# A change to a kernel

A Trainium2 kernel in Tile for eight cores. Each change is traced through the code before it is run; then its result is given, and at the end why.

## The inputs

From the reference program:

~~~python
kernel_name = 'mk_adaln_d1_jaxref_r8_3ce4e8'
_drawn_inputs = setup_float32
def setup_float32(seed: int=0):
    np.random.seed(seed)
    _w = jnp.asarray
    def _L0_attn_setup():
        import jax, jax.numpy as jnp
        import numpy as np
        B, S, D = (4, 256, 128)
        H = 16
        HD = D // H
        key = jax.random.key(0)
        ks = jax.random.split(key, 5)
        x = jax.random.normal(ks[0], (B, S, D), dtype=jnp.float32)
        w_qkv = jax.random.normal(ks[1], (3 * D, D), dtype=jnp.float32) * (1.0 / np.sqrt(D))
        b_qkv = jax.random.normal(ks[2], (3 * D,), dtype=jnp.float32) * 0.01
        w_out = jax.random.normal(ks[3], (D, D), dtype=jnp.float32) * (1.0 / np.sqrt(D))
        b_out = jax.random.normal(ks[4], (D,), dtype=jnp.float32) * 0.01
        return {'x': x, 'w_qkv': w_qkv, 'b_qkv': b_qkv, 'w_out': w_out, 'b_out': b_out}
    _L0_attn_in = _L0_attn_setup()
    def _L0_ffn_setup():
        import jax, jax.numpy as jnp
        import numpy as np
        import math
        DMODEL = 128
        DFF = 512
        NUM_EXPERTS = 8
        TOPK = 2
        CAP_FACTOR = 1.25
        EPS = 1.1920929e-07
        def _trunc_normal(key, shape, fan_in, scale=1.0):
            std = scale * (1.0 / fan_in) ** 0.5
            return jax.random.truncated_normal(key, -2.0, 2.0, shape, jnp.float32) * std
        key = jax.random.key(0)
        ks = jax.random.split(key, 5)
        return {'x': jax.random.normal(ks[0], (2, 256, DMODEL), jnp.float32), 'router_weight': _trunc_normal(ks[1], (NUM_EXPERTS, DMODEL), DMODEL), 'ff_pre_act_weight': _trunc_normal(ks[2], (NUM_EXPERTS, DFF, DMODEL), DMODEL), 'gate_weight': _trunc_normal(ks[3], (NUM_EXPERTS, DFF, DMODEL), DMODEL), 'ff_post_act_weight': _trunc_normal(ks[4], (NUM_EXPERTS, DMODEL, DFF), DFF)}
    _L0_ffn_in = _L0_ffn_setup()
    _L0_c = _w((lambda *s: np.random.randn(*s).astype(np.float32) * 0.05)(4, 128))
    _L0_wmod = _w((lambda *s: np.random.randn(*s).astype(np.float32) * 0.05)(128, 6 * 128) * 128 ** (-0.5))
    _d = {'L0_attn_x': _L0_attn_in['x'], 'L0_attn_w_qkv': _L0_attn_in['w_qkv'], 'L0_attn_b_qkv': _L0_attn_in['b_qkv'], 'L0_attn_w_out': _L0_attn_in['w_out'], 'L0_attn_b_out': _L0_attn_in['b_out'], 'L0_ffn_router_weight': _L0_ffn_in['router_weight'], 'L0_ffn_ff_pre_act_weight': _L0_ffn_in['ff_pre_act_weight'], 'L0_ffn_gate_weight': _L0_ffn_in['gate_weight'], 'L0_ffn_ff_post_act_weight': _L0_ffn_in['ff_post_act_weight'], 'L0_c': _L0_c, 'L0_wmod': _L0_wmod}
    _x0 = _d['L0_attn_x']
    _d['L0_attn_x'] = jax.random.normal(jax.random.fold_in(jax.random.key(0), 1), (4, 1024, 128), dtype=_x0.dtype)
    del _x0
    return _d
def setup_float32(seed=0):
    import zlib
    import numpy as np
    out = dict(_drawn_inputs(seed))
    spreads = {}
    factors = {'L0_attn_b_qkv': 8.0, 'L0_attn_b_out': 8.0}
    for name, (base, spread) in spreads.items():
        noise = np.random.default_rng([zlib.crc32(name.encode()), seed]).standard_normal(out[name].shape)
        drawn = base * np.exp(spread * noise) if base else spread * noise
        out[name] = jnp.asarray(drawn.astype(out[name].dtype))
    for name, factor in factors.items():
        out[name] = (out[name] * factor).astype(out[name].dtype)
    return out
def setup_inputs():
    return {k: jnp.asarray(v).astype(jnp.bfloat16) for k, v in setup_float32(0).items()}
~~~

## The kernel

This version passes the check below. Parts that the changes do not touch are left out, as marked.

~~~python
import contextlib
import numpy as np
import ml_dtypes
import concourse.bass as bass
import concourse.tile as tile
from concourse import mybir
from concourse.kernels.custom_comms.mesh import tile_mesh_allgather_device
F32 = mybir.dt.float32
BF = mybir.dt.bfloat16
ALU = mybir.AluOpType
ACTF = mybir.ActivationFunctionType
AX = mybir.AxisListType
GROUPS = [list(range(8))]
ALLC = ("core_a", "core_b", "hbm")
NEG = -1.0e30
CAP = 64
def input_shard_spec():
    return {
        "L0_attn_x": (("core_a", "core_b"), None, None),
        "L0_c": (("core_a", "core_b"), None),
        "L0_ffn_ff_pre_act_weight": (ALLC, None, None),
        "L0_ffn_gate_weight": (ALLC, None, None),
        "L0_ffn_ff_post_act_weight": (ALLC, None, None),
    }
def _consts():
    ident = np.eye(128, dtype=np.float32)
    tri = np.triu(np.ones((128, 128), np.float32), 1)
    iota = np.tile(np.arange(1, CAP + 1, dtype=np.float32)[None, :], (128, 1))
# ... lines 29 to 46 left out
def _slow_consts():
# ... lines 48 to 53 left out
    lower = np.tile(np.tril(np.ones((8, 8), np.float32), -1).reshape(1, 64), (128, 1))
# ... lines 55 to 59 left out
        first = np.concatenate([diag, np.zeros((64, 128))], axis=0)
# ... lines 61 to 67 left out
def kernel(tc, ins, outs):
# ... lines 69 to 88 left out
    wd_d = nc.dram_tensor("wscratch", [128, 8, 32], F32)
    with (
        contextlib.ExitStack() as stack,
        tc.tile_pool(name="const", bufs=1) as cp,
        tc.tile_pool(name="work", bufs=2) as wp,
        tc.tile_pool(name="small", bufs=3) as sp,
        tc.tile_pool(name="pp", bufs=4) as ppool,
        tc.tile_pool(name="psS", bufs=2, space=bass.MemoryType.PSUM) as psS,
        tc.tile_pool(name="psG", bufs=1, space=bass.MemoryType.PSUM) as psG,
        tc.tile_pool(name="psY", bufs=1, space=bass.MemoryType.PSUM) as psY,
        tc.tile_pool(name="psM", bufs=1, space=bass.MemoryType.PSUM) as psM,
    ):
        dum = cp.tile([128, 1], F32, name="dum")
        half = cp.tile([128, 1], F32, name="half")
        xt = cp.tile([128, 8, 128], BF, name="xt")
        xn = x_d[0].rearrange("(j t) d -> t j d", t=128)
        cc_ = cp.tile([128, 1], BF, name="ccol")
        wmod = cp.tile([128, 768], BF, name="wmod")
        cs0 = cp.tile([128, 144], BF, name="cs0")
        cs1 = cp.tile([128, 320], BF, name="cs1")
        ident, hm16 = cs0[:, 0:128], cs0[:, 128:144]
        tri, iota1, ones = cs1[:, 0:128], cs1[:, 128:192], cs1[:, 192:320]
        wq_n = cp.tile([128, 3, 128], BF, name="wq_n")
        bq = cp.tile([128, 4], BF, name="bq")
        cper = cp.tile([128, 256], BF, name="cper")
        perm, mk128 = cper[:, 0:128], cper[:, 128:256]
        we_n = cp.tile([128, 3, 512], BF, name="we_n")
        xv2 = x_d[0].rearrange("(m q t) d -> t q m d", t=2, q=128)
        xo = cp.tile([128, 4, 128], BF, name="xo")
        wo_n = cp.tile([128, 128], BF, name="wo_n")
        rw_n = cp.tile([8, 128], BF, name="rw_n")
        V = cp.tile([128, 8, 16, 9], BF, name="V")
        mine = [cp.tile([128, 128], BF, name=f"mine{i}") for i in range(4)]
        every = [cp.tile([128, 8, 128], BF, name=f"every{i}") for i in range(4)]
        wmine = cp.tile([128, 1536], BF, name="wmine")
        wall = cp.tile([128, 8, 1536], BF, name="wall")
        mhalf = half[:]
        ok = cp.tile([128, 4, 40], BF, name="ok")
        stat = cp.tile([128, 16], BF, name="stat")
        statall = cp.tile([128, 8, 16], BF, name="statall")
        flag = cp.tile([128, 1], mybir.dt.int32, name="flag")
        cc = stack.enter_context(tc.collective(replica_groups=GROUPS, shared_outs=[wall[:], statall[:]] + [t[:] for t in every], sems=6))
        wsem, gsem, *osem = cc.sems
        ET = mybir.EngineType
# ... lines 133 to 138 left out
        wz = cp.tile([128, 512], BF, name="wz")
        nc.vector.memset(wz[:], 0.0)
        def warm(k, n=512):
            wt = psS.tile([128, 2, 512], F32, name="warm", tag="S")
            for _ in range(k):
                nc.tensor.matmul(wt[:, 0, 0:n], lhsT=wz[:, 0:128], rhs=wz[:, 0:n], start=True, stop=True, skip_group_check=True)
# ... lines 145 to 169 left out
        st = cp.tile([128, 8, 6], F32, name="st1")
        mv = cp.tile([128, 8, 2], F32, name="mv1")
        rstd = cp.tile([128, 8], F32, name="rstd1")
        ve = cp.tile([128, 8], F32, name="ve1")
        xh = cp.tile([128, 8, 128], BF, name="xh")
        hT = cp.tile([128, 8, 128], BF, name="hT")
        QT = cp.tile([128, 512], BF, name="QT")
        KT = cp.tile([128, 1024], BF, name="KT")
        Qb = cp.tile([128, 4, 16, 128], BF, name="Qb")
        wT = cp.tile([128, 3, 128], BF, name="wT")
        mod = cp.tile([128, 8], F32, name="mod")
        oc = cp.tile([128, 2], F32, name="oc")
        qb = cp.tile([128, 2], F32, name="qb")
        gg = cp.tile([128, 2], F32, name="gg")
        hm = cp.tile([128, 16, 128], BF, name="hm_x")
        def gg_chain():
            sgn = sp.tile([128, 2], F32, name="sgn")
            gv = mod[:, 2:6:3]
            nc.vector.tensor_scalar(sgn[:], gv, 0.0, 2.0, ALU.is_ge, ALU.mult)
            nc.vector.tensor_scalar(sgn[:], sgn[:], -1.0, None, ALU.add)
            nc.vector.tensor_tensor(gg[:], gv, sgn[:], ALU.mult)
            nc.vector.scalar_tensor_tensor(gg[:], gg[:], 0.25, sgn[:], ALU.max, ALU.mult)
        def ln_stats(a, b):
            for j in range(a, b):
                nc.vector.bn_stats(st[:, j], xt[:, j])
            for j in range(a, b):
                nc.vector.bn_aggr(mv[:, j], st[:, j])
            nc.vector.tensor_scalar(ve[:, a:b], mv[:, a:b, 1], 1e-5, None, ALU.add)
            nc.gpsimd.tensor_tensor(rstd[:, a:b], ve[:, a:b], mhalf.to_broadcast([128, b - a]), ALU.pow)
        def ln_xh(a, b):
            for j in range(a, b):
                nc.vector.tensor_scalar(xh[:, j], xt[:, j], mv[:, j, 0:1], rstd[:, j : j + 1], ALU.subtract, ALU.mult)
        def perm_mm(tp, a, b):
            for j in range(a, b):
                nc.tensor.matmul(tp[:, (j - a) * 128 : (j - a + 1) * 128], lhsT=xh[:, j], rhs=perm, start=True, stop=True, skip_group_check=True)
        def q_mm(ps, i):
            nc.tensor.matmul(ps[:, 0:128], lhsT=wT[:, 0], rhs=hT[:, 2 * i : 2 * i + 2, 0:64], start=True, stop=True, skip_group_check=True)
        def qb_mul(eng, i, a, b):
            eng.tensor_tensor(Qb[:, i, a:b], QT[:, i * 128 : (i + 1) * 128].unsqueeze(1).to_broadcast([128, b - a, 128]), hm[:, a:b], ALU.mult)
        def v_evac(eng, ps, a, b):
            o, n = V[:, a:b, :, 0:8], ps.rearrange("p (j h e) -> p j h e", j=b - a, h=16)
            if eng is nc.scalar:
                eng.activation(o, n, ACTF.Copy)
            else:
                eng.tensor_copy(o, n)
        th = sp.tile([128, 1], F32, name="cth")
        nc.scalar.activation(th[:], cc_[:], ACTF.Tanh, scale=0.5)
        ln_stats(0, 2)
        th2 = sp.tile([128, 1], F32, name="cth2")
        nc.vector.tensor_scalar(th2[:], th[:], 0.5, 0.5, ALU.mult, ALU.add)
        sc = sp.tile([128, 1], BF, name="csil")
        nc.vector.tensor_tensor(sc[:], th2[:], cc_[:], ALU.mult)
        modp = psM.tile([128, 512], F32, name="m", tag="m")
        tpw = psG.tile([128, 1024], BF, name="tpw", tag="g")
# ... lines 224 to 237 left out
        Pd = [cp.tile([128, 2, 512], BF, name=f"Pd{n}") for n in range(4)]
        P0 = [cp.tile([128, 2, 512], BF, name=f"P0{n}") for n in range(3)]
# ... lines 240 to 244 left out
        ps0 = psS.tile([128, 1024], F32, name="ps0", tag="S")
        ps1 = psS.tile([128, 1024], F32, name="ps1", tag="S")
# ... lines 247 to 264 left out
        woT = cp.tile([128, 136], BF, name="woT")
        rwT = woT[:, 128:136]
        dgs = cp.tile([128, 128], BF, name="dgs")
        gbb = cp.tile([128, 128], F32, name="gbb")
        rwo = cp.tile([128, 16], BF, name="rwo")
        cst = cp.tile([128, 8], F32, name="cst")
        def prep(a, b, tiles, late):
# ... lines 272 to 276 left out
            ps = psG.tile([128, 512], F32, name="psx", tag="g")
# ... lines 278 to 284 left out
            psv = psG.tile([128, 512], F32, name="psv", tag="p")
# ... lines 286 to 309 left out
        def pool_qb(tiles):
            for i in tiles:
                for z in range(4):
                    qb_mul(nc.gpsimd, i, 4 * z, 4 * z + 4)
                    yield 2, False, False
        def misc_setup():
            wo_s = cp.tile([128, 128], BF, name="wo_s")
            nc.vector.tensor_scalar(wo_s[:], wo_n[:], gg[:, 0:1], None, ALU.mult)
            dg = cp.tile([128, 128], BF, name="dg")
            nc.vector.tensor_scalar(dg[:], ident, gg[:, 1:2], None, ALU.mult)
            bog = sp.tile([128, 2], F32, name="bog")
            nc.vector.tensor_tensor(bog[:, 0:1], bq[:, 3:4], gg[:, 0:1], ALU.mult)
            yield 1, True, False
            tp = psM.tile([128, 1024], BF, name="m", tag="m")
# ... lines 324 to 329 left out
            bcp = psM.tile([128, 512], F32, name="m", tag="m")
# ... lines 331 to 339 left out
        def weights():
            for m in range(3):
                yield 0, True, False
                tp = psM.tile([128, 1024], BF, name="m", tag="m")
                for c in range(4):
                    nc.tensor.transpose(tp[:, c * 128 : (c + 1) * 128], we_n[:, m, c * 128 : (c + 1) * 128], ident)
                yield 1, False, True
                nc.scalar.activation(wmine[:, m * 512 : (m + 1) * 512], tp[:, 0:512], ACTF.Copy)
            yield 1, False, False
            cc.remote_dma_broadcast_einops(wall[:], wmine[:], remote_sem=wsem, repeat="R p f -> S p R f")
            cc.wait_inc(wsem, 16, acquire=[wall[:]], expected_ns=9000)
            yield 1, False, False
# ... lines 352 to 400 left out
        def ydum(k):
            nc.tensor.matmul(ybank[:, 144 : 144 + k], lhsT=wz[:, 0:128], rhs=wz[:, 0:k], start=False, stop=True, skip_group_check=True)
        def emit_qk(u):
            i, pieces = u[0], u[1]
            S = psS.tile([128, 2, 512], F32, name="Sc", tag="S")
# ... lines 406 to 410 left out
            for (bk, col, h, j, qo, w) in pieces:
# ... lines 412 to 416 left out
                )
            return S
        def emit_exp(u, S):
            pt = u[2]
            if pt is None:
                pt = ppool.tile([128, 2, 512], BF, name="Pf")
            nc.scalar.activation(u[3](pt), u[3](S), ACTF.Exp)
            return pt
        def emit_mask(u, pt):
            for (eng, sl, m_) in u[4]:
                eng.tensor_tensor(sl(pt), sl(pt), m_, ALU.mult)
        def emit_pv(u, pt, y, first):
            for (bk, col, h, j, qo, w) in u[1]:
                nc.tensor.matmul(
                    y[:, h, :], lhsT=pt[:, bk, col + w - 128 : col + w], rhs=V[:, j, h, :],
                    start=first, stop=True, skip_group_check=True,
                )
                first = False
        def post(i, y):
            def mt(dt=F32):
                if i == 3:
                    z = psS.tile([128, 1024 if dt == F32 else 2048], dt, name="mS", tag="S")
                    return z
                return psM.tile([128, 512 if dt == F32 else 1024], dt, name="m", tag="m")
            hold = i < 3
            wm = warm
            if i == 3:
                rD = sp.tile([128, 16], F32, name="rD")
                nc.vector.reciprocal(rD[:], y[:, :, 8])
                yn = wp.tile([128, 16, 8], BF, name="yn")
                nc.vector.tensor_tensor(yn[:], y[:, :, 0:8], rD[:].unsqueeze(2).to_broadcast([128, 16, 8]), ALU.mult)
                while any(ln["g"] is misc for ln in lanes):
                    yield 1, False, False
                yield 0, False, False
                tp = mt(BF)
                nc.tensor.transpose(tp[:, 0:128], yn[:].rearrange("p a b -> p (a b)"), ident)
                wm(1)
                yT = wp.tile([128, 128], BF, name="yT")
                nc.vector.tensor_copy(yT[:], tp[:, 0:128])
                yield 1, False, False
# ... lines 457 to 459 left out
                wm(3)
                x1 = wp.tile([128, 128], F32, name="x1")
                nc.vector.tensor_tensor(x1[:], xo[:, i], po[:, 0:128], ALU.add)
                st2 = sp.tile([128, 6], F32, name="st2")
                nc.vector.bn_stats(st2[:], x1[:])
                mv2 = sp.tile([128, 2], F32, name="mv2")
                nc.vector.bn_aggr(mv2[:], st2[:])
                xc = wp.tile([128, 128], BF, name="xc")
                nc.vector.tensor_scalar(xc[:], x1[:], mv2[:, 0:1], None, ALU.subtract)
                ve2 = sp.tile([128, 1], F32, name="ve2")
                nc.vector.tensor_scalar(ve2[:], mv2[:, 1:2], 1e-5, None, ALU.add)
                rs = sp.tile([128, 1], F32, name="rs2")
                nc.gpsimd.tensor_tensor(rs[:], ve2[:], mhalf, ALU.pow)
                tp = mt(BF)
                nc.tensor.transpose(tp[:, 0:128], xc[:], ident)
                wm(1)
                yield 1, False, False
                xcT = wp.tile([128, 128], BF, name="xcT")
                nc.vector.tensor_copy(xcT[:], tp[:, 0:128])
                pl = mt()
                nc.tensor.matmul(pl[:, 0:8], lhsT=xcT[:], rhs=rwo[:, 0:8], start=True, stop=True)
                wm(2)
                xh2 = wp.tile([128, 128], BF, name="xh2")
                lg = sp.tile([128, 8], F32, name="lg3")
                nc.vector.scalar_tensor_tensor(lg[:], pl[:, 0:8], rs[:], cst[:], ALU.mult, ALU.add)
                pl = lg
                m8 = sp.tile([128, 8], F32, name="m8")
                nc.vector.max(m8[:], pl[:, 0:8])
                M = sp.tile([128, 8], BF, name="M")
                nc.vector.tensor_scalar(M[:], pl[:, 0:8], m8[:, 1:2], None, ALU.is_ge)
                nh = sp.tile([128, 1], F32, name="nh")
                nc.vector.tensor_scalar(nh[:], m8[:, 1:2], -0.5, None, ALU.mult)
                E1 = sp.tile([128, 8], F32, name="E1")
# ... lines 493 to 496 left out
                nc.tensor.matmul(pp[:, 0:8], lhsT=tri, rhs=M[:], start=True, stop=True)
                wm(2)
                T = sp.tile([128, 1], F32, name="T")
                nc.scalar.activation(T[:], m8[:, 0:1], ACTF.Tanh, bias=nh[:], scale=0.5)
                pm = sp.tile([128, 8], BF, name="pm")
                nc.vector.scalar_tensor_tensor(pm[:], pp[:, 0:8], 1.0, M[:], ALU.add, ALU.mult)
                P = wp.tile([128, 8, CAP], BF, name="P")
# ... lines 504 to 507 left out
                wm(1)
                w2 = sp.tile([128, 1], F32, name="w2")
                nc.vector.tensor_scalar(w2[:], T[:], -0.5, 0.5, ALU.mult, ALU.add)
                A = sp.tile([128, 8], F32, name="A")
                nc.vector.tensor_scalar(A[:], E1[:], T[:], w2[:], ALU.mult, ALU.add)
                W = sp.tile([128, 8], BF, name="W")
                nc.vector.tensor_tensor(W[:], A[:], M[:], ALU.mult)
                Pw = wp.tile([128, 8, CAP], BF, name="Pw")
                nc.gpsimd.tensor_tensor(Pw[:], P[:], W[:].unsqueeze(2).to_broadcast([128, 8, CAP]), ALU.mult)
                hG = wp.tile([128, 8, CAP], BF, name="hG")
                nc.scalar.activation(hG[:].rearrange("p a b -> p (a b)"), pg[:, 0:512], ACTF.Identity, bias=mod[:, 3:4], scale=oc[:, 1:2])
                PT = wp.tile([128, 4, 128], BF, name="PT")
                def pw_t():
                    tp = psY.tile([128, 1024], BF, name="y")
                    for kk in range(4):
                        nc.tensor.transpose(tp[:, kk * 128 : (kk + 1) * 128], Pw[:, 2 * kk : 2 * kk + 2].rearrange("p a b -> p (a b)"), ident)
                    nc.vector.tensor_copy(PT[:].rearrange("p a b -> p (a b)"), tp[:, 0:512])
                yield 1, False, False
            else:
                rD = sp.tile([128, 16], F32, name="rD")
                nc.vector.reciprocal(rD[:], y[:, :, 8])
                yn = wp.tile([128, 16, 8], BF, name="yn")
                nc.vector.tensor_tensor(yn[:], y[:, :, 0:8], rD[:].unsqueeze(2).to_broadcast([128, 16, 8]), ALU.mult)
                while any(ln["g"] is misc for ln in lanes):
                    yield 1, False, False
                yield 0, hold, False
                tp = mt(BF)
                nc.tensor.transpose(tp[:, 0:128], yn[:].rearrange("p a b -> p (a b)"), ident)
                yield 1, False, hold
                yT = wp.tile([128, 128], BF, name="yT")
                nc.vector.tensor_copy(yT[:], tp[:, 0:128])
                po = mt()
                nc.tensor.matmul(po[:, 0:128], lhsT=ones, rhs=dgs[:], start=True, stop=False)
                nc.tensor.matmul(po[:, 0:128], lhsT=yT[:], rhs=woT[:, 0:128], start=False, stop=True)
                yield 1, False, hold
                x1 = wp.tile([128, 128], F32, name="x1")
                nc.vector.tensor_tensor(x1[:], xo[:, i], po[:, 0:128], ALU.add)
                st2 = sp.tile([128, 6], F32, name="st2")
                nc.vector.bn_stats(st2[:], x1[:])
                mv2 = sp.tile([128, 2], F32, name="mv2")
                nc.vector.bn_aggr(mv2[:], st2[:])
                ve2 = sp.tile([128, 1], F32, name="ve2")
                nc.vector.tensor_scalar(ve2[:], mv2[:, 1:2], 1e-5, None, ALU.add)
                rs = sp.tile([128, 1], F32, name="rs2")
                nc.gpsimd.tensor_tensor(rs[:], ve2[:], mhalf, ALU.pow)
                yield 1, hold, False
                xh2 = wp.tile([128, 128], BF, name="xh2")
                nc.vector.tensor_scalar(xh2[:], x1[:], mv2[:, 0:1], rs[:], ALU.subtract, ALU.mult)
                tp = mt(BF)
                nc.tensor.transpose(tp[:, 0:128], xh2[:], ident)
                yield 1, False, hold
                h2T = wp.tile([128, 128], BF, name="h2T")
                nc.vector.tensor_scalar(h2T[:], tp[:, 0:128], oc[:, 1:2], mod[:, 3:4], ALU.mult, ALU.add)
# ... lines 561 to 563 left out
                m8 = sp.tile([128, 8], F32, name="m8")
                nc.vector.max(m8[:], pl[:, 0:8])
                M = sp.tile([128, 8], BF, name="M")
                nc.vector.tensor_scalar(M[:], pl[:, 0:8], m8[:, 1:2], None, ALU.is_ge)
                nh = sp.tile([128, 1], F32, name="nh")
                nc.vector.tensor_scalar(nh[:], m8[:, 1:2], -0.5, None, ALU.mult)
                E1 = sp.tile([128, 8], F32, name="E1")
# ... lines 571 to 574 left out
                T = sp.tile([128, 1], F32, name="T")
                nc.scalar.activation(T[:], m8[:, 0:1], ACTF.Tanh, bias=nh[:], scale=0.5)
                pm = sp.tile([128, 8], BF, name="pm")
                nc.vector.scalar_tensor_tensor(pm[:], pp[:, 0:8], 1.0, M[:], ALU.add, ALU.mult)
                P = wp.tile([128, 8, CAP], BF, name="P")
# ... lines 580 to 582 left out
                w2 = sp.tile([128, 1], F32, name="w2")
                nc.vector.tensor_scalar(w2[:], T[:], -0.5, 0.5, ALU.mult, ALU.add)
                A = sp.tile([128, 8], F32, name="A")
                nc.vector.tensor_scalar(A[:], E1[:], T[:], w2[:], ALU.mult, ALU.add)
                W = sp.tile([128, 8], BF, name="W")
                nc.vector.tensor_tensor(W[:], A[:], M[:], ALU.mult)
                Pw = wp.tile([128, 8, CAP], BF, name="Pw")
                nc.gpsimd.tensor_tensor(Pw[:], P[:], W[:].unsqueeze(2).to_broadcast([128, 8, CAP]), ALU.mult)
                yield 1, False, hold
                hG = wp.tile([128, 8, CAP], BF, name="hG")
                nc.scalar.activation(hG[:].rearrange("p a b -> p (a b)"), pg[:, 0:512], ACTF.Identity, bias=mod[:, 3:4], scale=oc[:, 1:2])
                tp = mt(BF)
                for kk in range(4):
                    nc.tensor.transpose(tp[:, kk * 128 : (kk + 1) * 128], Pw[:, 2 * kk : 2 * kk + 2].rearrange("p a b -> p (a b)"), ident)
                yield 1, False, hold
                PT = wp.tile([128, 4, 128], BF, name="PT")
                nc.vector.tensor_copy(PT[:].rearrange("p a b -> p (a b)"), tp[:, 0:512])
# ... lines 600 to 602 left out
            nc.gpsimd.tensor_tensor(stat[:, 0:8], stat[:, 0:8], M[:], ALU.add)
            acts = []
            gps = {}
            ts = {}
            def gp_mm(k):
                if i == 3 and k == 2:
                    g_ = psG.tile([128, 512], F32, name="gg_", tag="g")
                    p_ = psG.tile([128, 512], F32, name="gp_", tag="p")
                    gps[k] = (g_[:], p_[:])
                elif i == 3:
                    gt = psS.tile([128, 2, 512], F32, name="gt", tag="S")
                    gps[k] = (gt[:, 0], gt[:, 1])
                else:
                    g_ = psM.tile([128, 512], F32, name="m", tag="m") if k % 2 else psG.tile([128, 512], F32, name="gg_", tag="g")
                    p_ = psG.tile([128, 512], F32, name="gp_", tag="p")
                    gps[k] = (g_[:], p_[:])
                for m in (0, 1):
                    for e in range(2):
                        for c in range(4):
                            o = (c * 2 + e) * CAP
                            nc.tensor.matmul(
                                gps[k][m][:, o : o + CAP],
                                lhsT=wall[:, 2 * k + e, m * 512 + c * 128 : m * 512 + (c + 1) * 128],
                                rhs=hG[:, 2 * k + e], start=True, stop=True, skip_group_check=True,
                            )
            def silu(k):
                t = wp.tile([128, 512], BF, name="tanh")
                a = wp.tile([128, 4, 2, CAP], BF, name=f"a{k}")
                acts.append(a)
                if tail[0]:
                    if i == 2:
                        v = wp.tile([128, 512], BF, name="v")
                        nc.scalar.activation(v[:], gps[k][1], ACTF.Copy)
                        nc.scalar.activation(t[:], gps[k][0], ACTF.Silu)
                        nc.vector.tensor_tensor(a[:].rearrange("p a b c -> p (a b c)"), v[:], t[:], ALU.mult)
                        return
                    nc.scalar.activation(t[:], gps[k][0], ACTF.Silu)
                    nc.vector.tensor_tensor(a[:].rearrange("p a b c -> p (a b c)"), gps[k][1], t[:], ALU.mult)
                    return
                v = wp.tile([128, 512], BF, name="v")
                nc.vector.tensor_scalar(v[:], gps[k][1], 0.5, None, ALU.mult)
                nc.scalar.activation(t[:], gps[k][0], ACTF.Tanh, scale=0.5)
                ts[k] = (t, v)
            def glu(k):
                if k not in ts:
                    return
                t, v = ts[k]
                u = wp.tile([128, 512], BF, name="u")
                nc.vector.scalar_tensor_tensor(u[:], t[:], 1.0, gps[k][0], ALU.add, ALU.mult)
                nc.gpsimd.tensor_tensor(acts[k][:].rearrange("p a b c -> p (a b c)"), v[:], u[:], ALU.mult)
            def pe_mm(k):
                for e in range(2):
                    for c in range(4):
                        nc.tensor.matmul(
                            pe[64 * e : 64 * e + 64, k], lhsT=acts[k][:, c, e],
                            rhs=wall[:, 2 * k + e, 1024 + c * 128 : 1024 + (c + 1) * 128],
                            start=(k == (2 if i == 3 and k >= 2 else 0) and c == 0), stop=(c == 3), skip_group_check=True,
                        )
            if i == 3:
                pw_t()
            gp_mm(0)
            if i == 3:
                gp_mm(1)
                pe_t = psM.tile([128, 512], F32, name="m", tag="m")
                eo = wp.tile([128, 4, 128], BF, name="eo")
                pf = psY.tile([128, 512], F32, name="y")[:]
                def fin(k, pb):
                    nc.vector.tensor_tensor(eo[:, k : k + 2], pb, gbb[:].unsqueeze(1).to_broadcast([128, 2, 128]), ALU.mult)
                    for kk in (k, k + 1):
                        nc.tensor.matmul(pf[:, 0:128], lhsT=PT[:, kk], rhs=eo[:, kk], start=(kk == 0), stop=(kk == 3))
                v4 = lambda t: t[:].rearrange("p (a b) -> p a b", a=4)
                silu(0)
                while len(lanes) > 1:
                    yield 1, False, False
                gp_mm(2)
                pe = v4(pe_t)
                pe_mm(0)
                silu(1)
                pe_mm(1)
                pe_2 = psS.tile([128, 2, 512], F32, name="pe2", tag="S")
                gp_mm(3)
# ... lines 684 to 687 left out
                silu(2)
                fin(0, pe[:, 0:2])
                pe = pe_2[:, 0].rearrange("p (a b) -> p a b", a=4)
                pe_mm(2)
                silu(3)
                pe_mm(3)
                fin(2, pe[:, 2:4])
                nc.vector.tensor_tensor(mine[i][:], pf[:, 0:128], x1[:], ALU.add)
            else:
                ffn[0] += 1
                yield 1, False, hold
                for k in range(4):
                    if k:
                        glu(k - 1)
                    silu(k)
                    if k < 3:
                        gp_mm(k + 1)
                    yield 1, False, hold
                pe_t = psG.tile([128, 512], F32, name="pe", tag="p")
                pe = pe_t[:].rearrange("p (a b) -> p a b", a=4)
                glu(3)
                pe_mm(0)
                pe_mm(1)
                yield 1, False, False
                pe_mm(2)
                pe_mm(3)
                ffn[0] -= 1
            if i < 3:
                if not tail[0]:
                    yield 1, False, False
                eo = wp.tile([128, 4, 128], BF, name="eo")
                nc.scalar.activation(eo[:], pe, ACTF.Copy)
                yield 1, False, False
                if tail[0]:
                    pf = psM.tile([128, 512], F32, name="m", tag="m")[:]
                else:
                    pf = psG.tile([128, 512], F32, name="pf", tag="g")[:]
                for k in range(4):
                    nc.tensor.matmul(pf[:, 0:128], lhsT=PT[:, k], rhs=eo[:, k], start=(k == 0), stop=(k == 3))
                yield 1, False, False
                fg = wp.tile([128, 128], F32, name="fg")
                nc.vector.tensor_tensor(fg[:], pf[:, 0:128], gbb[:], ALU.mult)
                nc.vector.tensor_tensor(mine[i][:], x1[:], fg[:], ALU.add)
                yield 1, False, False
# ... lines 732 to 734 left out
            yield 1, False, False
        lanes = []
        tail = [False]
        clock = [0]
        mlock = [None]
        def run_lanes(final=False):
            for ln in list(lanes):
                while ln in lanes and (final or ln["t"] <= clock[0]):
                    if ln["m"] and mlock[0] not in (None, ln["g"]):
                        break
                    try:
# ... lines 746 to 751 left out
                    except StopIteration:
                        lanes.remove(ln)
                        if mlock[0] is ln["g"]:
                            mlock[0] = None
        def add(g, delay=0, first=False):
            lanes.insert(0 if first else len(lanes), {"g": g, "t": clock[0] + delay, "m": False})
        def drain(g):
            while any(ln["g"] is g for ln in lanes):
                run_lanes()
                clock[0] += 1
# ... lines 762 to 767 left out
        N = len(units)
        S = emit_qk(units[0])
        y = None
        pts = {}
        def pv(n):
            nonlocal y, ybank
            i = units[n][0]
            first = n == 0 or units[n - 1][0] != i
            if first:
                ybank = psY.tile([128, 512], F32, name="y")
                y = ybank[:, 0:144].rearrange("p (a b) -> p a b", b=9)
            emit_pv(units[n], pts.pop(n), y, first)
            if n + 1 == N or units[n + 1][0] != i:
                add(post(i, y), first=i > 0)
        for n, u in enumerate(units):
            if n + 1 < N:
                ni = units[n + 1][0]
                if ni != u[0] and ni in preps:
                    drain(preps[ni])
                Sn = emit_qk(units[n + 1])
# ... lines 788 to 793 left out
            S = Sn
        tail[0] = True
        nc.scalar.activation(dum[:], dum[:], ACTF.Silu)
        pv(N - 1)
        while lanes:
            run_lanes()
            clock[0] += 1
        gt = psS.tile([128, 2, 512], F32, name="gsum", tag="S")
        nc.tensor.matmul(gt[:, 0, 0:128], lhsT=ones, rhs=statall[:].rearrange("p a b -> p (a b)"), start=True, stop=True)
        tot = sp.tile([128, 16], F32, name="tot")
        nc.vector.reduce_sum(tot[:], gt[:, 0, 0:128].rearrange("p (r s) -> p s r", s=16), axis=AX.X)
        tok = sp.tile([128, 12], F32, name="tok")
# ... lines 806 to 813 left out
        def slow():
            with tc.tile_pool(name="slow", bufs=1) as lp, tc.tile_pool(name="slow2", bufs=1) as l2:
                pid2 = nc.sync.partition_id()
                smask = lp.tile([128, 4, 1024], BF, name="smask")
                nc.sync.dma_start(out=smask[:].rearrange("p a b -> p (a b)"), in_=smask_d[bass.ds(pid2 % 2, 1)].squeeze(0))
                myidx = lp.tile([128, 4], F32, name="myidx")
                nc.sync.dma_start(out=myidx[:], in_=idx_d[bass.ds(pid2, 1)].squeeze(0))
                lower = lp.tile([128, 64], F32, name="lower")
                nc.sync.dma_start(out=lower[:], in_=lower_d[:, :])
                order = lp.tile([128, 4096], F32, name="order")
                nc.sync.dma_start(out=order[:], in_=order_d[0:1, :].to_broadcast([128, 4096]))
                yall = lp.tile([128, 64, 9], F32, name="yall")
                x1s = lp.tile([128, 4, 128], F32, name="x1s")
                h2s = lp.tile([128, 4, 128], BF, name="h2s")
                wts = lp.tile([128, 4, 8], F32, name="wts")
                wrk = lp.tile([128, 8, 4], F32, name="wrk")
                Qf = Qb[:].rearrange("p i h q -> p (i h) q")
                with tc.For_i(0, 64, 1) as n:
                    qn = l2.tile([128, 128], BF, name="qn")
                    nc.vector.tensor_copy(qn[:].unsqueeze(1), Qf[:, bass.ds(n, 1), :])
                    vn = l2.tile([128, 8, 9], BF, name="vn")
                    nc.vector.tensor_copy(vn[:].unsqueeze(2), V[:, :, bass.ds(n % 16, 1), :])
                    S = psS.tile([128, 2, 512], F32, name="Sl", tag="S")
                    for j in range(8):
                        nc.tensor.matmul(S[:, j // 4, (j % 4) * 128 : (j % 4 + 1) * 128], lhsT=qn[:], rhs=KT[:, j * 128 : (j + 1) * 128], start=True, stop=True, skip_group_check=True)
                    Sm = l2.tile([128, 1024], F32, name="Sm", tag="b4")
                    nc.vector.tensor_tensor(Sm[:].unsqueeze(1), S[:].rearrange("p a b -> p (a b)").unsqueeze(1), smask[:, bass.ds(n // 16, 1), :], ALU.add)
                    mx = l2.tile([128, 1], F32, name="mx")
                    nc.vector.reduce_max(mx[:], Sm[:], axis=AX.X)
                    nc.vector.tensor_scalar(Sm[:], Sm[:], mx[:], None, ALU.subtract)
                    Pb = l2.tile([128, 1024], BF, name="Pb", tag="b2")
                    nc.scalar.activation(Pb[:], Sm[:], ACTF.Exp)
                    tp = psG.tile([128, 1024], BF, name="tpl", tag="g")
                    for j in range(8):
                        nc.tensor.transpose(tp[:, j * 128 : (j + 1) * 128], Pb[:, j * 128 : (j + 1) * 128], ident)
                    Pt = l2.tile([128, 1024], BF, name="Pt")
                    nc.vector.tensor_copy(Pt[:], tp[:])
                    yp = psM.tile([128, 512], F32, name="m", tag="m")
# ... lines 852 to 854 left out
                with tc.For_i(0, 4, 1) as i:
                    yi = l2.tile([128, 16, 9], F32, name="yi")
                    nc.vector.tensor_copy(yi[:].unsqueeze(1), yall[:].rearrange("p (i h) e -> p i h e", i=4)[:, bass.ds(i, 1)])
                    rD = l2.tile([128, 16], F32, name="rDl")
                    nc.vector.reciprocal(rD[:], yi[:, :, 8])
                    yn = l2.tile([128, 16, 8], BF, name="ynl")
                    nc.vector.tensor_tensor(yn[:], yi[:, :, 0:8], rD[:].unsqueeze(2).to_broadcast([128, 16, 8]), ALU.mult)
                    tp = psG.tile([128, 1024], BF, name="tpl", tag="g")
                    nc.tensor.transpose(tp[:, 0:128], yn[:].rearrange("p a b -> p (a b)"), ident)
                    yT = l2.tile([128, 128], BF, name="yTl")
                    nc.vector.tensor_copy(yT[:], tp[:, 0:128])
                    po = psM.tile([128, 512], F32, name="m", tag="m")
                    nc.tensor.matmul(po[:, 0:128], lhsT=ones, rhs=dgs[:], start=True, stop=False)
                    nc.tensor.matmul(po[:, 0:128], lhsT=yT[:], rhs=woT[:, 0:128], start=False, stop=True)
                    xi = l2.tile([128, 128], F32, name="xi")
                    nc.vector.tensor_tensor(xi[:].unsqueeze(1), xo[:, bass.ds(i, 1), :], po[:, 0:128].unsqueeze(1), ALU.add)
                    nc.vector.tensor_copy(x1s[:, bass.ds(i, 1), :], xi[:].unsqueeze(1))
                    st2 = l2.tile([128, 6], F32, name="st2l")
                    nc.vector.bn_stats(st2[:], xi[:])
                    mv2 = l2.tile([128, 2], F32, name="mv2l")
                    nc.vector.bn_aggr(mv2[:], st2[:])
                    ve2 = l2.tile([128, 1], F32, name="ve2l")
                    nc.vector.tensor_scalar(ve2[:], mv2[:, 1:2], 1e-5, None, ALU.add)
                    rs = l2.tile([128, 1], F32, name="rs2l")
                    nc.gpsimd.tensor_tensor(rs[:], ve2[:], mhalf, ALU.pow)
                    xh2 = l2.tile([128, 128], BF, name="xh2l")
                    nc.vector.tensor_scalar(xh2[:], xi[:], mv2[:, 0:1], rs[:], ALU.subtract, ALU.mult)
                    tp2 = psG.tile([128, 1024], BF, name="tpl", tag="g")
                    nc.tensor.transpose(tp2[:, 0:128], xh2[:], ident)
                    hi = l2.tile([128, 128], BF, name="hi")
                    nc.vector.tensor_scalar(hi[:], tp2[:, 0:128], oc[:, 1:2], mod[:, 3:4], ALU.mult, ALU.add)
                    nc.vector.tensor_copy(h2s[:, bass.ds(i, 1), :], hi[:].unsqueeze(1))
                    pl = psM.tile([128, 512], F32, name="m", tag="m")
                    nc.tensor.matmul(pl[:, 0:8], lhsT=hi[:], rhs=rwT, start=True, stop=True)
                    lg = l2.tile([128, 8], F32, name="lg")
                    nc.vector.tensor_copy(lg[:], pl[:, 0:8])
                    G = l2.tile([128, 8, 8], F32, name="Gt")
                    Q = l2.tile([128, 8, 8], F32, name="Qt")
# ... lines 893 to 898 left out
                    sel = l2.tile([128, 8], F32, name="sel")
                    nc.vector.reduce_sum(sel[:], G[:], axis=AX.X)
                    nc.vector.tensor_scalar(sel[:], sel[:], 2.0, None, ALU.is_lt)
                    mx = l2.tile([128, 1], F32, name="mxr")
                    nc.vector.reduce_max(mx[:], lg[:], axis=AX.X)
                    nc.vector.tensor_scalar(lg[:], lg[:], mx[:], None, ALU.subtract)
                    ex = l2.tile([128, 8], F32, name="exl")
                    nc.scalar.activation(ex[:], lg[:], ACTF.Exp)
                    nc.vector.tensor_tensor(ex[:], ex[:], sel[:], ALU.mult)
                    sm = l2.tile([128, 1], F32, name="smr")
# ... lines 909 to 914 left out
                wev = lp.tile([128, 8, 32], F32, name="wev")
                tile_mesh_allgather_device(tc, wev[:], wrk[:].rearrange("p a b -> p (a b)"), "R p f -> S p R f", replica_groups=GROUPS)
                wv = lp.tile([128, 8, 8, 4], F32, name="wv")
                nc.vector.tensor_copy(wv[:], wev[:].rearrange("p r (e i) -> p e r i", e=8))
                nc.sync.dma_start(out=wd_d[:, :, :], in_=wv[:].rearrange("p e r i -> p e (r i)"))
                kwT = lp.tile([128, 8, 4], F32, name="kwT")
                with tc.For_i(0, 8, 1) as e:
                    wb = lp.tile([128, 128, 32], F32, name="wb")
                    nc.sync.dma_start(out=wb[:].unsqueeze(2), in_=wd_d[:, bass.ds(e, 1), :].unsqueeze(0).to_broadcast([128, 128, 1, 32]))
                    wbf = wb[:].rearrange("p a b -> p (a b)")
                    wc = l2.tile([128, 4], F32, name="wc")
                    nc.vector.tensor_copy(wc[:].unsqueeze(1), wrk[:, bass.ds(e, 1), :])
                    rk = l2.tile([128, 4], F32, name="rk")
                    for i in range(4):
                        gb_ = lp.tile([128, 4096], BF, name="cgb", tag="big")
# ... lines 930 to 934 left out
                kw = lp.tile([128, 4, 8], F32, name="kw")
                nc.vector.tensor_tensor(kw[:], kwT[:].rearrange("p e i -> p i e"), wts[:], ALU.mult)
                ks = lp.tile([128, 4], F32, name="ks")
# ... lines 938 to 941 left out
                acc = lp.tile([128, 4, 128], F32, name="accl")
                nc.vector.memset(acc[:], 0.0)
                with tc.For_i(0, 32, 1) as n:
                    i_, e_ = bass.ds(n // 8, 1), bass.ds(n % 8, 1)
                    wn = l2.tile([128, 2048], BF, name="wn", tag="b4")
                    nc.vector.tensor_copy(wn[:, 0:1536].unsqueeze(1), wall[:, e_, :])
                    hn = l2.tile([128, 128], BF, name="hn")
                    nc.vector.tensor_copy(hn[:].unsqueeze(1), h2s[:, i_, :])
                    kn = l2.tile([128, 1], F32, name="kn")
                    nc.vector.tensor_copy(kn[:].unsqueeze(1), kw[:].rearrange("p i e -> p (i e)")[:, bass.ds(n, 1)].unsqueeze(2))
                    g_ = psG.tile([128, 512], F32, name="gg_", tag="g")
                    p_ = psG.tile([128, 512], F32, name="gp_", tag="p")
# ... lines 954 to 956 left out
                    t = l2.tile([128, 512], F32, name="tl", tag="b2")
# ... lines 958 to 960 left out
                    a = l2.tile([128, 512], BF, name="al")
                    nc.vector.tensor_tensor(a[:], t[:], p_[:], ALU.mult)
                    po = psM.tile([128, 512], F32, name="m", tag="m")
# ... lines 964 to 967 left out
                mine_s = lp.tile([128, 4, 128], BF, name="mine_s")
                nc.vector.tensor_tensor(mine_s[:], acc[:], x1s[:], ALU.add)
                es = lp.tile([128, 4096], BF, name="cgb", tag="big")[:].rearrange("p (r f) -> p r f", r=8)
# ... lines 971 to 979 left out
~~~

## The check

Each version is built for the chip and then run in the instruction-level simulator with its race detector on. The run must end, and the outputs must be finite and agree with the reference within bounds. A version can fail by a data race, a semaphore race, a deadlock, NaN or inf, wrong values, a read of memory that it has not written, or a refusal by the build. The simulator fills memory that was never written with NaN and refuses most reads of bytes that still belong to an earlier tile. Tile gives a tile its slot at its first write; tiles of one tag take their slots in the order in which the code first writes them, while other ready work may be reordered; a deadlock over slots is found when the kernel is built. The race detector takes semaphore waits and drains, with what follows from them, as order. Queue order serves between TensorE's matmuls and transposes, except in the row-tile case below; on another engine it does not order a compute instruction's write after an earlier compute instruction's read, whatever the distance. It also counts as data races, when nothing orders them, two engines on one PSUM bank and 32-partition quadrant, reads included; two matmuls from different row tiles of one tiling mode into one bank and quadrant; and two Pool instructions in which different Q7 cores both read or both write the same 16 partitions, the cores being counted from each operand's start partition. A wait on an engine's compute instruction covers its earlier compute instructions. Most reads of SBUF or PSUM bytes last written under another tensor's name are refused, padding included.

## Change 1, to the kernel above

~~~diff
--- before.py
+++ after.py
@@ -453,11 +453,11 @@
                 wm(1)
                 yT = wp.tile([128, 128], BF, name="yT")
                 nc.vector.tensor_copy(yT[:], tp[:, 0:128])
-                yield 1, False, False
                 po = mt()
                 nc.tensor.matmul(po[:, 0:128], lhsT=ones, rhs=dgs[:], start=True, stop=False)
                 nc.tensor.matmul(po[:, 0:128], lhsT=yT[:], rhs=woT[:, 0:128], start=False, stop=True)
-                wm(3)
+                wm(1)
+                yield 1, False, False
                 x1 = wp.tile([128, 128], F32, name="x1")
                 nc.vector.tensor_tensor(x1[:], xo[:, i], po[:, 0:128], ALU.add)
                 st2 = sp.tile([128, 6], F32, name="st2")
@@ -505,7 +505,6 @@
                 yield 1, False, False
                 pg = mt()
                 nc.tensor.matmul(pg[:, 0:512], lhsT=xh2[:], rhs=P[:].rearrange("p a b -> p (a b)"), start=True, stop=True)
-                wm(1)
                 w2 = sp.tile([128, 1], F32, name="w2")
                 nc.vector.tensor_scalar(w2[:], T[:], -0.5, 0.5, ALU.mult, ALU.add)
                 A = sp.tile([128, 8], F32, name="A")
@@ -634,7 +633,7 @@
                         v = wp.tile([128, 512], BF, name="v")
                         nc.scalar.activation(v[:], gps[k][1], ACTF.Copy)
                         nc.scalar.activation(t[:], gps[k][0], ACTF.Silu)
-                        nc.vector.tensor_tensor(a[:].rearrange("p a b c -> p (a b c)"), v[:], t[:], ALU.mult)
+                        ts[k] = (t, v, None)
                         return
                     nc.scalar.activation(t[:], gps[k][0], ACTF.Silu)
                     nc.vector.tensor_tensor(a[:].rearrange("p a b c -> p (a b c)"), gps[k][1], t[:], ALU.mult)
@@ -646,7 +645,10 @@
             def glu(k):
                 if k not in ts:
                     return
-                t, v = ts[k]
+                t, v = ts[k][:2]
+                if len(ts[k]) == 3:
+                    nc.vector.tensor_tensor(acts[k][:].rearrange("p a b c -> p (a b c)"), v[:], t[:], ALU.mult)
+                    return
                 u = wp.tile([128, 512], BF, name="u")
                 nc.vector.scalar_tensor_tensor(u[:], t[:], 1.0, gps[k][0], ALU.add, ALU.mult)
                 nc.gpsimd.tensor_tensor(acts[k][:].rearrange("p a b c -> p (a b c)"), v[:], u[:], ALU.mult)
@@ -658,39 +660,38 @@
                             rhs=wall[:, 2 * k + e, 1024 + c * 128 : 1024 + (c + 1) * 128],
                             start=(k == (2 if i == 3 and k >= 2 else 0) and c == 0), stop=(c == 3), skip_group_check=True,
                         )
+            gp_mm(0)
             if i == 3:
                 pw_t()
-            gp_mm(0)
-            if i == 3:
                 gp_mm(1)
-                pe_t = psM.tile([128, 512], F32, name="m", tag="m")
                 eo = wp.tile([128, 4, 128], BF, name="eo")
-                pf = psY.tile([128, 512], F32, name="y")[:]
                 def fin(k, pb):
                     nc.vector.tensor_tensor(eo[:, k : k + 2], pb, gbb[:].unsqueeze(1).to_broadcast([128, 2, 128]), ALU.mult)
                     for kk in (k, k + 1):
                         nc.tensor.matmul(pf[:, 0:128], lhsT=PT[:, kk], rhs=eo[:, kk], start=(kk == 0), stop=(kk == 3))
-                v4 = lambda t: t[:].rearrange("p (a b) -> p a b", a=4)
+                v4 = lambda t: t.rearrange("p (a b) -> p a b", a=4)
                 silu(0)
-                while len(lanes) > 1:
-                    yield 1, False, False
+                yield 1, False, False
+                pe_t = psM.tile([128, 512], F32, name="m", tag="m")
                 gp_mm(2)
-                pe = v4(pe_t)
+                gp_mm(3)
+                silu(1)
+                pe = v4(pe_t[:])
                 pe_mm(0)
-                silu(1)
+                silu(2)
                 pe_mm(1)
+                yield 1, False, False
+                pf = psY.tile([128, 512], F32, name="y")[:]
+                silu(3)
                 pe_2 = psS.tile([128, 2, 512], F32, name="pe2", tag="S")
-                gp_mm(3)
+                fin(0, pe[:, 0:2])
+                pe = v4(pe_2[:, 0])
+                pe_mm(2)
+                pe_mm(3)
                 with nc.allow_low_precision("counts of at most 160 are exact"):
                     nc.vector.reduce_sum(stat[:, 8:9], ok[:].rearrange("p a b -> p (a b)"), axis=AX.X)
                 cc.remote_dma_broadcast_einops(statall[:], stat[:], remote_sem=gsem, repeat="R p f -> S p R f")
                 cc.wait_inc(gsem, 16, acquire=[statall[:]], expected_ns=3000)
-                silu(2)
-                fin(0, pe[:, 0:2])
-                pe = pe_2[:, 0].rearrange("p (a b) -> p a b", a=4)
-                pe_mm(2)
-                silu(3)
-                pe_mm(3)
                 fin(2, pe[:, 2:4])
                 nc.vector.tensor_tensor(mine[i][:], pf[:, 0:128], x1[:], ALU.add)
             else:
@@ -700,6 +701,18 @@
                     if k:
                         glu(k - 1)
                     silu(k)
+                    if tail[0] and k == 1:
+                        yield 1, False, hold
+                        gp_mm(2)
+                        silu(2)
+                        yield 1, False, hold
+                        glu(1)
+                        gp_mm(3)
+                        yield 1, False, hold
+                        glu(2)
+                        silu(3)
+                        yield 1, False, hold
+                        break
                     if k < 3:
                         gp_mm(k + 1)
                     yield 1, False, hold
@@ -719,7 +732,7 @@
                 nc.scalar.activation(eo[:], pe, ACTF.Copy)
                 yield 1, False, False
                 if tail[0]:
-                    pf = psM.tile([128, 512], F32, name="m", tag="m")[:]
+                    pf = psY.tile([128, 512], F32, name="y")[:]
                 else:
                     pf = psG.tile([128, 512], F32, name="pf", tag="g")[:]
                 for k in range(4):
@@ -778,7 +791,7 @@
                 y = ybank[:, 0:144].rearrange("p (a b) -> p a b", b=9)
             emit_pv(units[n], pts.pop(n), y, first)
             if n + 1 == N or units[n + 1][0] != i:
-                add(post(i, y), first=i > 0)
+                add(post(i, y), first=0 < i < 3)
         for n, u in enumerate(units):
             if n + 1 < N:
                 ni = units[n + 1][0]
~~~

### Trace

1. The hunks, in order.
 - post(3) projection: the `yield` moves from before `po` to after it, and `wm(3)` becomes `wm(1)` (psS tag "S").
 - After `pg`, `wm(1)` goes (tag "S").
 - `silu`, tail with i == 2: the multiply into `a` is replaced by `ts[k] = (t, v, None)`.
 - `glu`: a three-element entry does that multiply on VectorE.
 - post(3) body: `gp_mm(0)` precedes `pw_t()`; the wait on `len(lanes) > 1` goes; `gp_mm(3)`, `silu`, `pe_mm`, `fin` and the stat broadcast are reordered; `pe_t` (tag "m"), `pf` (tag "y") and `pe_2` (tag "S") are created later; `v4` takes an AP.
 - post(2) loop: a tail branch at k == 1 ends in `break`.
 - post(2) tail: `pf` moves from psM "m" to psY "y".
 - `add(post(i, y), first=0 < i < 3)`: post(3) goes to the end of the lanes.

2. PSUM layout. psS has 2 slots of [128, 1024] F32, which is 4 banks; psG has "g" and "p", 2 banks; psY "y" 1; psM "m" 1. The total is 8 and nothing is added. Each `pf` and `pe` region is one 2 KiB bank, and GpSimd gets no PSUM operand: the new multiply uses SBUF `v` and `t` on VectorE.

3. Projection hunk. Does a yield between `po` and `x1` strand an "S" slot? `po` is held until the `tensor_tensor` that writes `x1`, issued on the next step. The warm tile takes the other slot and ends with its own matmul. The printed code of post(2) takes no "S" tile, and the units' score tiles have been emitted before the tail. `po`'s reader needs `xo` and an `x1` slot. No cycle follows. Warm results are never read, so fewer of them alter no value.

4. `silu` and `glu` for i == 2. Who writes `acts[k]` before `pe_mm(k)` reads it? `acts.append(a)` stays in `silu`, so indices 0 to 3 stay in order. The write moves to `glu(k)`. In the tail branch entered at k == 1 the order is:
 - k = 0: `silu(0)`, `gp_mm(1)`, yield;
 - k = 1: `glu(0)`, `silu(1)`, yield, `gp_mm(2)`, `silu(2)`, yield, `glu(1)`, `gp_mm(3)`, yield, `glu(2)`, `silu(3)`, yield, `break`;
 - afterwards `glu(3)`, then `pe_mm(0)` to `pe_mm(3)`.
 All four are multiplied once, before their reads.

5. What if the tail flag turns over in the middle? If `silu(0)` ran before the tail, `ts[0]` has two elements and `glu(0)` reads `gps[0][0]`, emitted before `gp_mm(2)` reuses "g". Between `silu(1)` and the branch test there is no yield, so `ts[1]` has three elements inside the branch. If the flag turns at k = 2 or 3, the old loop goes on and `glu(k - 1)` accepts either form. For i below 2 in a tail, `silu` still multiplies and `glu` returns because k is absent. Both orders hold.

6. SBUF slots in that branch: "tanh" and "v" have bufs=2. `t2` reuses t0's slot after `glu(0)`; `t3` reuses t1's after `glu(1)`; both precede in the code. "a0" to "a3" have separate tags with two slots each, so the post before last is the one that has to be finished. PSUM: `gp_mm(3)` takes "m" again, freed by `silu(1)`'s Silu read, and "p", freed by `silu(2)`'s Copy. These close.

7. post(3), tag "S". `gp_mm(0)` and `gp_mm(1)` fill two slots. `gp_mm(3)` is the third; its slot comes from tile 0, whose readers are in `silu(0)`, emitted before it. `pe_2` is the fourth; it needs tile 1, whose readers are in `silu(1)`, also emitted. `gps[3]` is read by `silu(3)` and remains in the other slot. "g" and "p" for k = 2 are read by `silu(2)`. No reader is trapped behind its own writer.

8. Can removing `while len(lanes) > 1` interlock post(2) and post(3)? Take the bad interleaving, in which post(3)'s `gp_mm(2)` and `pe_mm(0)` are emitted before post(2)'s `gp_mm(3)`.
 - `"p"` and `"g"` of post(3) are released by `silu(2)`, which needs a "tanh" slot; post(2)'s t1 and t2 leave by `glu(1)` and `glu(2)`.
 - "m": `pe_t` of post(3) is released by the multiply in `fin(0)`. That multiply reads `pe` and writes `eo`; it does not need the "y" slot, which only the following matmuls use.
 - "y": if post(2)'s `pf` is ahead of post(3)'s, it needs post(2)'s `gp_mm(3)` in "m" and "p", which are released as above. If post(3)'s is ahead, it spans `fin(0)` to `fin(2)` without a yield.
 No chain comes back on itself. post(2) also now stands earlier in the lanes, so it is normally further on.

9. "y" with three tiles: unit 3's `ybank`, `tp` in `pw_t`, and the two `pf`. post(2) chooses psY only when `tail[0]` is set. The next statement that touches PSUM after the flag is `pv(N - 1)`, before any lane runs, so all writes to `ybank` seen in print are emitted. Its readers `rD` and `yn` may come after post(2)'s `pf` in the code, but they depend only on `y` and on small SBUF slots; the later tile waits for them. Does `pw_t` after `gp_mm(0)` leave `PT` unwritten? Its first reader is `fin(0)`, two yields later.

10. Values. `pe_mm(0)` starts with `start` true for c == 0 in both 64-partition halves, k = 1 overwrites cleared columns of the same bank; after `pe = v4(pe_2[:, 0])`, k = 2 starts afresh and k = 3 follows. The PSUM page of the Trainium skill says that a first matmul clears the bits of the bank in the quadrants written, and that a later one overwrites where the bit is clear; the two halves are different quadrants, and k = 1 and 3 use other columns. `pe_2[:, 1]` is never read. `pf` begins at kk == 0 and ends at kk == 3 with no matmul of another group in its bank between. `pe`, `pf` and `v4` are set before `fin` or `pe_mm` call them, and `v4` gets APs everywhere.

11. Broadcast of `stat`. post(2)'s addition of M to `stat[:, 0:8]` comes before its `gp_mm(0)`. Could post(3) broadcast earlier? post(2) was added a whole group of units before and runs first on each tick, while post(3) passes many yields first. `run_lanes` is left out, so its exact ticks are not stated. `gsem` is still used once, with its 16 and its acquire; a possible reorder against post(2)'s output broadcast involves other semaphores. The reduce under `allow_low_precision` is kept.

12. Engine neighbours. The added VectorE multiply depends on ScalarE's `v` and `t`, tracked by Tile. The read of `pe` by VectorE in `fin(0)` and the writes to `pe_2` are in different banks. No Pool instruction is added.

13. Weighing. The riskiest new access is post(2)'s `pf` in the "y" slot beside post(3)'s running work without the lane wait. It closes because `fin(0)`'s multiply frees `pe_t` without "y", and `rD` and `yn` free `ybank` without post(2). No fault is met in the printed lines; the remaining doubt is the left-out lane driver. The forecast is a pass.

Verdict before the run: it passes the check (chance of passing: 83 in 100).

### Result

The version passed the check.

## Why change 1 passed

A near version deadlocked:

~~~text
concourse.bass_interp.DeadlockException: Deadlock detected!
Tile y_2044 (needed by I-2051, InstMatmult from kernel.py::671) is waiting for a slot of tag 'y' (without tag= or offset=, a tile's tag is its name) of pool 'psY' (bufs=1); all of that tag's slots are held by y_2039.
If the tiles on a line above must be live at the same time, raise bufs= for their tag or give some of them another tag.
Core 0, ins I-2052, InstMatmult from kernel.py::671 deadlocked waiting for instruction I-2051, InstMatmult from kernel.py::671 to start in instruction I-2052
[cut]
~~~

From that version to this one:

~~~diff
--- before.py
+++ after.py
@@ -792,5 +792,5 @@
             emit_pv(units[n], pts.pop(n), y, first)
             if n + 1 == N or units[n + 1][0] != i:
-                add(post(i, y), first=i > 0)
+                add(post(i, y), first=0 < i < 3)
         for n, u in enumerate(units):
             if n + 1 < N:
~~~

The place most likely to break is the one-slot tag `"y"` of `psY`, which post(2)'s tail `pf` now shares with post(3)'s. post(2) writes `pf`, yields, and reads it only on its next step, in `nc.vector.tensor_tensor(fg[:], pf[:, 0:128], gbb[:], ALU.mult)`. With the wait on `len(lanes) > 1` gone, post(3) can write its own `pf` in between.

`add(post(i, y), first=0 < i < 3)` appends post(3) behind post(2). When both stand one step from these lines, post(2) emits the `fg` read before post(3)'s `fin(0)` asks for the slot.

The near version's `first=i > 0` put post(3) in front. Its message has `y_2044`, needed by I-2051, waiting for `y_2039`. The numbers fit one shared count: four matmuls of post(2)'s loop fill 2040 to 2043, then post(3) makes `pf` (2044), two `silu(3)` tiles, its two instructions, `pe_2` and the multiply, and I-2051 is `fin(0)`'s first matmul. So post(3) asked before post(2)'s `fg` read was emitted. Why that read was not brought forward the cut message does not say; likely its place behind the waiting matmul. The deciding rule is that a slot is held until its tile's last reader has run; the message shows `y_2039` still holding the only one.

On a chip. No chip run of this version is shown, and a pass in the simulator leaves that open.

The trace in hindsight. The forecast was right, but the pass is closed only in part: step 8 mentions that post(2) "now stands earlier in the lanes" and gives it no weight.

Step 8 is false in "No chain comes back on itself" for post(2)'s `pf` ahead: it traces how that `pf` gets written, not the `fg` read one yield later. The near version, differing only in lane order, deadlocks there.

Step 13 is false in "It closes because `fin(0)`'s multiply frees `pe_t` without "y"": that multiply also exists in the deadlocked version; the append order closes it.

Step 9 is false in "three tiles": it lists four, `ybank`, `tp` and the two `pf`. Its "the later tile waits for them" has step 8's gap, since it lets a read of `ybank` be emitted after the write that needs its slot; the pass shows only that no deadlock came of it here.

Step 11 leans on the left-out `run_lanes`.

To carry over. When a change moves one generator's tile to a single-slot tag that a second generator also uses, and drops the wait between them, check that the first one's last read is emitted before the second one's first write, including their order within one scheduling tick.
